# A change to a kernel

A Trainium2 kernel in raw Bass for eight cores. Each change is traced through the code before it is run; then its result is given, and at the end why.

## The inputs

From the reference program:

~~~python
kernel_name = 'mk_early_fusion_d2_tok_img768_r4_0912c6'
~~~

The reference program's inputs, by name, type and shape, before any split over the cores:

~~~text
x: float32 [32, 3, 64, 64]
txt: float32 [32, 77, 192]
L0_tok_W: float32 [192, 768]
L0_tok_b: float32 [192]
L0_attn_qkv_weight: float32 [576, 192]
L0_attn_qkv_bias: float32 [576]
L0_attn_proj_weight: float32 [192, 192]
L0_attn_proj_bias: float32 [192]
L0_ffn_gate_w: float32 [8, 192]
L0_ffn_shared_gate: float32 [2, 768, 192]
L0_ffn_shared_up: float32 [2, 768, 192]
L0_ffn_shared_down: float32 [2, 192, 768]
L0_ffn_routed_gate: float32 [8, 768, 192]
L0_ffn_routed_up: float32 [8, 768, 192]
L0_ffn_routed_down: float32 [8, 192, 768]
L1_attn_W_in: float32 [192, 1548]
L1_attn_conv_w: float32 [4, 1548]
L1_attn_theta_raw: float32 [1, 1, 12, 64, 1]
L1_attn_w_int_raw: float32 [1, 1, 6, 2, 64, 1]
L1_attn_decay_slopes: float32 [12]
L1_attn_score_scale: float32 [12]
L1_attn_score_bias: float32 [12]
L1_attn_phase_scale: float32 [12]
L1_attn_gated_norm_weight: float32 [1536]
L1_attn_W_readout: float32 [12, 128, 384]
L1_attn_W_gate: float32 [192, 1536]
L1_attn_W_out: float32 [2304, 192]
L1_ffn_ln1_g: float32 [192]
L1_ffn_ln1_b: float32 [192]
L1_ffn_qkv_w: float32 [576, 192]
L1_ffn_proj_w: float32 [192, 192]
L1_ffn_proj_b: float32 [192]
L1_ffn_ln2_g: float32 [192]
L1_ffn_ln2_b: float32 [192]
L1_ffn_gate_w: float32 [8, 192]
L1_ffn_gate_b: float32 [8]
L1_ffn_w1: float32 [8, 768, 192]
L1_ffn_b1: float32 [8, 768]
L1_ffn_w2: float32 [8, 192, 768]
L1_ffn_b2: float32 [8, 192]
~~~

## The kernel

This version passes the check below. Parts that the changes do not touch are left out, as marked.

~~~python
from contextlib import ExitStack, contextmanager
import numpy as np
import concourse.bass as bass
from concourse import mybir
F32 = mybir.dt.float32
BF16 = mybir.dt.bfloat16
I32 = mybir.dt.int32
ALU = mybir.AluOpType
ACT = mybir.ActivationFunctionType
X = mybir.AxisListType.X
NCORES = 8
BALL, NP_, NTXT, D = 32, 16, 77, 192
B = BALL // NCORES
L = NP_ + NTXT
T = B * L
TP = 124
TPG = 3
SPG = 4
GT = TP * TPG
G = T // GT
NTILE = T // TP
D1 = D - 128
KP = 768
HEADS, HD = 12, 16
HID, NE = 768, 8
IC = HID // 128
assert GT == SPG * L and G * GT == T and G == 1
class Core:
    def __init__(self, nc, ctx):
        self.nc = nc
        self.cleared = []
        self.stored = nc.alloc_semaphore("stored")
        self.H = self.sb(ctx, "H", [TP, NTILE * D])
        self.x0 = self.sb(ctx, "x0", [128, T])
        self.x1 = self.sb(ctx, "x1", [128, T])
        self.gmax = self.sb(ctx, "gmax", [128, 2])
        self.wmax = self.sb(ctx, "wmax", [128, 2])
        self.ident = self.sb(ctx, "ident", [128, 128])
        self.ones_row = self.sb(ctx, "ones_row", [1, 128])
        self.eps5 = self.sb(ctx, "eps5", [128, 1])
        self.eps6 = self.sb(ctx, "eps6", [128, 1])
        self.kbd = self.sb(ctx, "kbd", [128, HEADS // 4, SPG, 4, L])
        self.vo = self.sb(ctx, "vo", [L, SPG, HEADS, HD + 1])
        self.PS = ctx.enter_context(nc.psum_tensor("PS", [128, 8, 512], F32))
    def sb(self, ctx, name, shape, dt=F32):
        return ctx.enter_context(self.nc.sbuf_tensor(name, shape, dt))
    def keep_busy(self, pe, count):
        unit = self.ident[:, :].bitcast(BF16)
        for _ in range(count):
            pe.matmul(self.PS[:, 7, 0:256], unit[:, 0:128], unit[:, :], start=True, stop=True)
    def sem(self, ctx, name):
        self.sems.append(self.nc.alloc_semaphore(name))
        return self.sems[-1]
    @contextmanager
    def phase(self):
        self.sems = []
        with ExitStack() as ctx:
            yield ctx
        for sem in self.sems:
            self.nc.gpsimd.sem_clear(sem)
        self.nc.extend_free_semaphores([sem.num for sem in self.cleared])
        self.cleared = self.sems
# ... lines 63 to 65 left out
NST = NTT + NPT
# ... lines 67 to 72 left out
def embed(k, a, loads, mw, aw):
    nc = k.nc
    KC = KP // 128
    with k.phase() as ctx:
# ... lines 77 to 81 left out
        st = k.sb(ctx, "em_st", [128, NST + NTILE, 6])
        mv = k.sb(ctx, "em_mv", [128, NST + NTILE, 2])
        sd, rs, nb = (k.sb(ctx, "em_" + n, [128, NST + NTILE]) for n in ("sd", "rs", "nb"))
        xt = k.sb(ctx, "em_xt", [TP, NTILE, D])
# ... lines 86 to 93 left out
        stats = k.sem(ctx, "em_stats")
        aggr = [k.sem(ctx, f"em_aggr{g}") for g in range(4)]
# ... lines 96 to 101 left out
        turned = k.sem(ctx, "em_turned")
# ... lines 103 to 113 left out
        with nc.Block() as block:
            @block.sync
            def _(sp):
# ... lines 117 to 136 left out
            def _(po):
                po.memset(k.kbd[:, :, :, :, :], 0.0)
                for u in range(SPG):
                    po.memset(k.vo[:, u, :, HD:HD + 1], 1.0)
            @block.vector
            def _(v):
# ... lines 143 to 149 left out
                done = {"stats": 0, "halved": 0}
# ... lines 151 to 203 left out
            def _(pe):
# ... lines 205 to 229 left out
            def _(act):
                setup_scalar(act)
                def root(g):
                    lo, hi, p = groups[g]
                    act.wait_ge(aggr[g], hi - lo)
                    act.activation(sd[0:p, lo:hi], mv[0:p, lo:hi, 1], ACT.Sqrt, bias=k.eps5[0:p, :]).then_inc(sd_ready[g], 1)
                def sizes(g):
                    lo, hi, p = groups[g]
                    act.wait_ge(rs_ready[g], 1)
                    for x in range(lo, hi):
                        act.activation(size_of(g, slice(x - lo, x - lo + 1))[:, 0, :], tok[0:p, x, :], ACT.Abs,
                                       scale=rs[0:p, x:x + 1], bias=nb[0:p, x:x + 1]).then_inc(normed[g], 1)
# ... lines 242 to 246 left out
                for m in range(NPT):
                    act.wait_ge(mm, m + 1)
                    act.activation(tok[:, NTT + m, :], k.PS[:, m, 0:D], ACT.Copy).then_inc(ev, 1)
                sizes(TEXT1)
                root(IMAGE)
                root(OWN)
                sizes(IMAGE)
# ... lines 254 to 264 stand in the diff
        self.stats = k.sem(ctx, tag + "stats")
        self.aggr = k.sem(ctx, tag + "aggr")
        self.sd_ready = k.sem(ctx, tag + "sd_ready")
        self.rs_ready = k.sem(ctx, tag + "rs_ready")
# ... lines 269 to 289 stand in the diff
        for t in range(NTILE):
            dst = self.xt[:, t, :] if self.keep is None else self.keep[:, t * D:(t + 1) * D]
            v.tensor_scalar(dst, src[:, t * D:(t + 1) * D], mv[:, t * 2:t * 2 + 1],
                            self.rs[:, t:t + 1], ALU.subtract, ALU.mult).then_inc(self.xt_ready, 1)
    def tensor(self, pe):
        k = self.k
        for j in range(NTILE):
            pe.wait_ge(self.xt_ready, j + 1)
# ... lines 298 to 338 stand in the diff
    WQK = 2 * NC * 128
# ... lines 340 to 342 left out
    with k.phase() as ctx:
        w0, w1, p0, p1 = aw.w0, aw.w1, aw.p0, aw.p1
# ... lines 345 to 353 left out
        sm = k.sb(ctx, tag + "sm", [128, 16])
# ... lines 355 to 366 stand in the diff
            if count > 0:
                e.wait_ge(s[sem], count)
        def ready(e):
            e.wait_ge(aw.w_in, 16 * len(aw.loads))
# ... lines 371 to 378 left out
        with nc.Block() as block:
            @block.sync
            def _(sp):
                if inner:
                    inner.load(sp)
                if sync_work:
                    sync_work(sp)
            @block.gpsimd
            def _(po):
                po.memset(oT1[D1:128, :], 0.0).then_inc(s["rows_set"], 1)
                po.wait_ge(s["rows_set"], 1)
                po.memset(oT1[D1:D1 + 1, :], 1.0).then_inc(s["ones_set"], 1)
                po.wait_ge(s["ones_set"], 1)
                if pool_work:
                    if smooth:
                        po.wait_ge(s["smoothed"], 4)
                    pool_work(po)
            @block.vector
            def _(v):
# ... lines 398 to 403 stand in the diff
                        v.tensor_scalar(sm[0:n, 6 + c:7 + c], sm[0:n, 6 + c:7 + c], -0.65, None, ALU.mult).then_inc(s["smooth_sum"], 1)
                    v.wait_ge(s["smooth_sum"], 2)
                    for c, n in enumerate((128, D1)):
                        v.scalar_tensor_tensor(sm[0:n, 8 + c:9 + c], sm[0:n, 4 + c:5 + c], 0.35, sm[0:n, 6 + c:7 + c],
                                               ALU.mult, ALU.add).then_inc(s["smooth_sum"], 1)
# ... lines 409 to 423 left out
                def keep_k(c):
                    v.wait_ge(s["k_mm"], c + 1)
                    for j in (2, 3):
                        r = slice(32 * j, 32 * j + 32)
                        src = k.PS[r, KB[c], 0:GT].rearrange("p (s l) -> p s l", s=SPG)
# ... lines 429 to 458 left out
                normalise(SPG - 1)
# ... lines 460 to 472 stand in the diff
                        for q, src in ((0, k.gmax), (2, k.wmax)):
                            act.activation(sm[0:n, 4 + q + c:5 + q + c], src[0:n, c:c + 1], ACT.Ln).then_inc(s["smooth_ln"], 1)
                    act.wait_ge(s["smooth_sum"], 4)
                    for c, n in enumerate((128, D1)):
                        act.activation(sm[0:n, 10 + c:11 + c], sm[0:n, 8 + c:9 + c], ACT.Exp).then_inc(s["smooth_exp"], 1)
# ... lines 478 to 483 left out
                def keep_k(c):
                    act.wait_ge(s["k_mm"], c + 1)
                    for j in (0, 1):
                        r = slice(32 * j, 32 * j + 32)
                        src = k.PS[r, KB[c], 0:GT].rearrange("p (s l) -> p s l", s=SPG)
# ... lines 489 to 511 left out
                        turned_out(n // NC - 2)
# ... lines 513 to 522 stand in the diff
                ready(pe)
                def q_or_k(half, c):
                    wc = slice((half * NC + c) * 128, (half * NC + c + 1) * 128)
                    y = k.PS[:, (SB, KB)[half][c], 0:GT]
                    pe.matmul(y, w0[:, wc], k.x0[:, :], start=True, stop=False)
                    pe.matmul(y, w1[:, wc], k.x1[:, :], start=False, stop=True).then_inc(s[("q_mm", "k_mm")[half]], 1)
# ... lines 529 to 596 left out
class ExpertBuffers:
    def __init__(self, k, ctx, tag, up, down, n_up, gate, gate_b=None):
        self.up, self.down, self.n_up = up, down, n_up
        self.xh = k.sb(ctx, tag + "xh", [128, T], BF16)
        self.xl = k.sb(ctx, tag + "xl", [128, T], BF16)
        self.xr = k.sb(ctx, tag + "xr", [128, T], BF16)
        self.f0 = k.sb(ctx, tag + "f0", [128, SLOTS, n_up])
        self.f1 = k.sb(ctx, tag + "f1", [128, SLOTS, n_up])
        self.fd = k.sb(ctx, tag + "fd", [128, SLOTS, IC * D])
        self.ul, self.rl = (k.sb(ctx, tag + n, [128, SLOTS, n_up], BF16) for n in ("ul", "rl"))
        self.dl = k.sb(ctx, tag + "dl", [128, SLOTS, IC * D], BF16)
        self.w_in = [nc_sem(k, tag + f"w_in{h}") for h in range(SLOTS)]
        self.up_low = nc_sem(k, tag + "up_low")
        self.down_low = nc_sem(k, tag + "down_low")
        self.gate, self.gate_b = gate, gate_b
        self.g0 = k.sb(ctx, tag + "g0", [128, NE])
        self.g1 = k.sb(ctx, tag + "g1", [D1, NE])
        self.gbias = k.sb(ctx, tag + "gbias", [TP, NE])
        self.gate_in = nc_sem(k, tag + "gate_in")
        self.n_gate = 2 + (gate_b is not None)
# ... lines 617 to 622 left out
    def load(self, sp, e):
        h = e % SLOTS
        for dst, src in ((self.f0[:, h, :], self.up[e, 0:128, :]),
                         (self.f1[0:D1, h, :], self.up[e, 128:D, :]),
                         (self.f1[D1:2 * D1, h, :], self.up[e, 128:D, :]),
                         (self.fd[:, h, :].rearrange("p (c n) -> p c n", n=D),
                          self.down[e].rearrange("(c p) n -> p c n", p=128))):
            sp.dma_start(dst, src).then_inc(self.w_in[h], 16)
    def high(self, full, h, cols):
        return full[:, h, cols].bitcast(BF16)[:, 1::2]
    def low(self, po, e):
# ... lines 634 to 636 left out
        po.tensor_tensor(self.ul[:, h, :], self.f0[:, h, :], self.high(self.f0, h, every), ALU.subtract)
        po.tensor_tensor(self.rl[:, h, :], self.f1[:, h, :], self.high(self.f1, h, every), ALU.subtract).then_inc(self.up_low, 1)
        po.tensor_tensor(self.dl[:, h, :], self.fd[:, h, :], self.high(self.fd, h, slice(0, IC * D)), ALU.subtract).then_inc(self.down_low, 1)
# ... lines 640 to 647 stand in the diff
            k.sb(ctx, tag + n, [TP, NTILE, NE]) for n in ("lg", "pr", "key", "cand", "oh1", "oh2", "rank"))
# ... lines 649 to 654 left out
        self.x_high = k.sem(ctx, tag + "x_high")
        self.x_low = k.sem(ctx, tag + "x_low")
        self.done = 0
# ... lines 658 to 669 left out
    def load(self, sp):
        if self.b2 is not None:
            sp.dma_start(self.b2s[:, :, :], self.b2).then_inc(self.b2_in, 16)
    def logits(self, pe):
        k, eb = self.k, self.eb
# ... lines 675 to 691 left out
        pe.matmul(self.k.PS[0:TP, self.BANK, 0:D], self.cwT[:, :], self.b2s[:, t, :], start=True, stop=True).then_inc(self.b_mm, 1)
# ... lines 693 to 700 stand in the diff
        act.wait_ge(self.shifted, 1)
        act.activation(self.pr[:, :, :], self.pr[:, :, :], ACT.Exp).then_inc(self.exp_ready, 1)
    def turned_weights(self, act):
        act.wait_ge(self.cw_turned, 1)
        act.activation(self.cwT[:, :], self.k.PS[0:NTILE * NE, self.BANK, 0:TP], ACT.Copy).then_inc(self.cwT_ready, 1)
    def after(self, v, ins):
        self.done += 1
        ins.then_inc(self.step, 1)
        v.wait_ge(self.step, self.done)
    def shift(self, v):
        k, eb, lg = self.k, self.eb, self.lg
        for e in range(NE):
            ins = v.memset(self.rank[:, :, e], float(NE - e))
# ... lines 714 to 721 stand in the diff
            v.wait_ge(eb.gate_in, 16 * eb.n_gate)
            self.after(v, v.tensor_tensor(lg[:, :, :], lg[:, :, :], eb.gbias[:, :].unsqueeze(1).to_broadcast([TP, NTILE, NE]), ALU.add))
        self.after(v, v.tensor_reduce(self.r1[:, 0, :], lg[:, :, :], X, ALU.max))
        v.tensor_tensor(self.pr[:, :, :], lg[:, :, :], self.over(0), ALU.subtract).then_inc(self.shifted, 1)
# ... lines 726 to 731 left out
    def best(self, v, n):
        cand, oh = self.cand, (self.oh1, self.oh2)[n]
        src = self.pr if self.on_softmax else self.lg
        if n == 1:
            self.after(v, v.scalar_tensor_tensor(self.key[:, :, :], self.oh1[:, :, :], -1e30, src[:, :, :], ALU.mult, ALU.add))
            src = self.key
# ... lines 738 to 742 left out
    def weights(self, v):
# ... lines 744 to 751 left out
        if self.b2 is not None:
            v.sem_inc(self.cw_ready, 1)
    def add_biases(self, v, t):
# ... lines 755 to 761 stand in the diff
    LAG = 2
    NB = 3
    NCW = cw.shape[1] // NTILE
    GATE = (0, 1)
    UP = (2, 3) if gated else (0, 1, 2)
# ... lines 767 to 784 stand in the diff
        act_ready = k.sem(ctx, tag + "act_ready")
        hf_ready = k.sem(ctx, tag + "hf_ready")
        hi_ready = k.sem(ctx, tag + "hi_ready")
# ... lines 788 to 793 stand in the diff
        with nc.Block() as block:
            @block.sync
            def _(sp):
                norm.load(sp)
                router.load(sp)
                if b1 is not None:
                    sp.dma_start(b1s[:, :], b1).then_inc(b1_in, 16)
                for e in range(SLOTS, n_exp):
                    sp.wait_ge(down_mm, (e - SLOTS + 1) * IC)
# ... lines 803 to 808 stand in the diff
                    po.tensor_tensor(k.H[:, :], k.H[:, :], src[:, :], ALU.add).then_inc(added, 1)
                for e in range(SLOTS, n_exp):
                    eb.low(po, e)
                if pool_more:
                    pool_more(po)
            @block.tensor
            def _(pe):
                def first(e, c):
                    n = e * IC + c
                    h = e % SLOTS
                    if n == 0:
                        pe.wait_ge(router.x_high, 2)
                        pe.wait_ge(router.x_low, 2)
                    if c == 0:
                        pe.wait_ge(eb.w_in[h], 16 * eb.N_LOADS * (e // SLOTS + 1))
# ... lines 824 to 830 stand in the diff
                        y = k.PS[:, GATE[n % 2], 0:GT] if q < NQ - 1 else up_bank(n)
                        pe.matmul(y, uh, xh[:, :], start=True, stop=False)
                        pe.matmul(y, uh, xl[:, :], start=False, stop=False)
# ... lines 834 to 837 left out
                def second(e, c):
# ... lines 839 to 845 left out
                    for j in range(TPG):
                        if c == 0:
                            after(pe, y_added, (e - 2) * TPG + (2, 2, 3)[j])
                        y = down_tile(e, j)
                        t = slice(j * TP, (j + 1) * TP)
# ... lines 851 to 859 stand in the diff
                    first(e, c)
                    if b2 is not None and e == 1 and c < IC - 1:
# ... lines 862 to 867 left out
                for e, c in steps[-LAG:]:
# ... lines 869 to 877 stand in the diff
                act.preload_act_table(ACT.Silu if gated else ACT.Gelu)
                for e in range(n_exp):
                    for c in range(IC):
# ... lines 881 to 885 left out
                        else:
                            act.activation(up_bank(n), up_bank(n), ACT.Gelu,
                                           bias=b1s[:, e * IC + c:e * IC + c + 1]).then_inc(hf_ready, 1)
                        if b2 is not None and n == IC:
                            router.turned_weights(act)
# ... lines 891 to 900 stand in the diff
                        v.wait_ge(router.b_added, j + 1)
                    r = k.H[:, j * D:(j + 1) * D]
                    v.scalar_tensor_tensor(r, down_tile(e, j), cw[:, j * NCW + e:j * NCW + e + 1], r,
                                           ALU.mult, ALU.add).then_inc(y_added, 1)
                norm.vector(v)
                router.shift(v)
                for e in range(n_exp):
                    for c in range(IC):
# ... lines 909 to 923 left out
                        after(v, down_mm, n - NB + 1)
                        v.tensor_tensor(lo[:, c % NB, :], up_bank(n), hi[:, c % NB, :], ALU.subtract).then_inc(lo_ready, 1)
                        if e > 0 and 2 <= c < 2 + TPG:
# ... lines 927 to 932 stand in the diff
NZ = 1 + NKC + 2 * NQC
# ... lines 934 to 942 left out
class MixerWeights:
    def __init__(self, k, ctx, tag, a):
        sb = lambda n, shape: k.sb(ctx, tag + n, shape)
        self.wi0 = sb("wi0", [128, NWI * 128])
        self.wi1 = sb("wi1", [128, NWI * 128])
# ... lines 948 to 951 left out
        self.wo = sb("wo", [128, 3 * NKC, D])
# ... lines 953 to 971 left out
        for dst, src in self.small_loads:
            sp.dma_start(dst, src).then_inc(self.small_in, 16)
    def load_part(self, sp, part):
        for dst, src in (self.readout_loads, self.out_loads, self.in_loads, self.gate_loads)[part]:
            sp.dma_start(dst, src).then_inc(self.readout_in if part == 0 else self.w_in, 16)
    def scale(self, po):
# ... lines 978 to 987 left out
TH, WINT, PSC, TMP, PSA, STH, CBIAS, NSTH = range(8)
def mixer_setup(k, ctx, mw):
    par, hp, tw = mw.par, mw.hp, mw.tw
    s = {n: k.sem(ctx, "mm_" + n) for n in ("par_a", "par_v", "tw_a", "par_ready", "tw_ready")}
    def scalar(act):
        act.wait_ge(mw.small_in, 16 * len(mw.small_loads))
        act.activation(par[:, TH, :], par[:, TH, :], ACT.Sigmoid).then_inc(s["par_a"], 1)
        act.activation(par[:, PSA, :], par[:, PSC, :], ACT.Abs).then_inc(s["par_a"], 1)
        act.activation(par[:, STH, :], par[:, PSC, :], ACT.Sign).then_inc(s["par_a"], 1)
        act.activation(hp[:, 3:4], hp[:, 2:3], ACT.Abs).then_inc(s["tw_a"], 1)
        act.preload_act_table_set("natural_log_exp_and_others")
        act.activation(par[:, WINT, :], par[:, WINT, :], ACT.Exp).then_inc(s["par_a"], 1)
        act.wait_ge(s["tw_a"], 1)
        act.activation(hp[:, 4:5], hp[:, 3:4], ACT.Exp, scale=-1.0).then_inc(s["tw_a"], 1)
        act.wait_ge(s["tw_a"], 2)
        act.activation(hp[:, 5:6], hp[:, 4:5], ACT.Ln, bias=1.0).then_inc(s["par_a"], 1)
        act.wait_ge(s["tw_ready"], 1)
        act.activation(tw[:, :], tw[:, :], ACT.Exp, scale=hp[:, 7:8]).then_inc(s["tw_a"], 1)
        act.wait_ge(s["par_ready"], 2)
    def vector(v):
# ... lines 1008 to 1022 left out
        v.tensor_scalar(par[:, CBIAS, :], par[:, TH, :], -1.0, float(np.pi / 2), ALU.mult, ALU.add).then_inc(s["par_ready"], 1)
        v.wait_ge(s["par_v"], 6)
# ... lines 1025 to 1031 stand in the diff
    with k.phase() as ctx:
        wi0, wi1, wg0, wg1, wr, wo, cwt = mw.wi0, mw.wi1, mw.wg0, mw.wg1, mw.wr, mw.wo, mw.cwt
        par, hp, tw, ones, mean = mw.par, mw.hp, mw.tw, mw.ones, mw.mean
        sb = lambda n, *shape: k.sb(ctx, tag + n, [128, *shape])
# ... lines 1036 to 1041 left out
        yg = sb("yg", NKC, 2, GT)
# ... lines 1043 to 1045 left out
        sq = sb("sq", 2, 2, GT)
        z0, st, sa, pw, pd, iv = (sb(n, L) for n in ("z0", "st", "sa", "pw", "pd", "iv"))
# ... lines 1048 to 1060 stand in the diff
        CB = (0, 1, 6, 7, 0, 1, 6, 7, 0, 1, 6, 7, 6)
        CBPREV = tuple(max((j for j in range(i) if CB[j] == CB[i]), default=-1) for i in range(NZ))
# ... lines 1063 to 1065 left out
        WB, RT, RO, SS, RB, OB = 2, 3, (0, 4), 7, 2, (6, 3)
        out_tile = lambda j: k.PS[0:TP, OB[j // 2], (j % 2) * D:(j % 2 + 1) * D]
# ... lines 1068 to 1078 left out
        def after(e, sem, count):
            if count > 0:
                e.wait_ge(s[sem], count)
        def loaded(e):
            e.wait_ge(mw.w_in, 16 * len(mw.loads))
        with nc.Block() as block:
# ... lines 1085 to 1093 stand in the diff
                    after(pe, "z_taken", CBPREV[PLACE[m]] + 1)
                    if m == 0:
# ... lines 1096 to 1112 left out
                def spread(c, what):
# ... lines 1114 to 1147 left out
                def spread_scale():
                    pe.wait_ge(s["rs_ready"], 1)
                    for j in range(NTILE):
# ... lines 1151 to 1166 stand in the diff
                gate(0)
                conv(4)
# ... lines 1169 to 1192 left out
                for c in range(NKC):
# ... lines 1194 to 1202 left out
                    if c + 2 < NKC:
                        spread(c + 2, 1)
# ... lines 1205 to 1218 stand in the diff
                    act.activation(zdst(m), conv_out(m), ACT.Copy, scale=cwt[:, m, KS - 1:KS]).then_inc(s["tap_a"], 1)
# ... lines 1220 to 1243 left out
                def trig(c):
# ... lines 1245 to 1250 left out
                    act.activation(cs[:, c % 2, 1, :], r[:, c, :], ACT.Sin, scale=par[:, NSTH, c:c + 1],
                                   bias=par[:, STH, c:c + 1]).then_inc(s["trig_ready"], 1)
# ... lines 1253 to 1260 left out
                def keep(c, q):
# ... lines 1262 to 1325 left out
                for c in range(NKC):
# ... lines 1327 to 1343 left out
                    keep(c, 1)
                    if c == LAST:
                        tanh(0)
# ... lines 1347 to 1355 stand in the diff
                    n = 1 if m == 0 else SPG
# ... lines 1357 to 1421 left out
                def gated(c):
# ... lines 1423 to 1430 left out
                    v.tensor_tensor(yg[:, c, :, :], yg[:, c, :, :], rb.unsqueeze(1).to_broadcast([128, 2, GT]), ALU.mult).then_inc(s["gs_ready"], 1)
                    v.tensor_tensor(gr[:, c, :], gr[:, c, :], rb, ALU.mult).then_inc(s["gs_ready"], 1)
                def values(c):
                    v.wait_ge(s["th_ready"], 2 * c + 1)
                    v.scalar_tensor_tensor(yg[:, c, :, :], yg[:, c, :, :], 1.0, zz[:, c, :, :], ALU.add, ALU.mult).then_inc(s["y_ready"], 1)
                    v.wait_ge(s["th_ready"], 2 * c + 2)
                    v.scalar_tensor_tensor(gr[:, c, :], gr[:, c, :], 1.0, yr[:, c, :], ALU.add, ALU.mult).then_inc(s["y_ready"], 1)
# ... lines 1438 to 1454 left out
                v.tensor_reduce(ms[0:TP, :], k.PS[0:TP, SS, 400:400 + NKC * NTILE].rearrange("p (c j) -> p j c", j=NTILE),
                                X, ALU.add).then_inc(s["ms_ready"], 1)
                v.wait_ge(s["rt_ready"], 1)
                v.reciprocal(rs[0:TP, :], rt[0:TP, :]).then_inc(s["rs_ready"], 1)
                scaled(0)
                for c in range(NKC):
# ... lines 1461 to 1470 stand in the diff
                    po.wait_ge(s["az_ready"], c + 1)
                    po.tensor_scalar(dd[:, c, :], dd[:, c, :], par[:, TMP, c:c + 1], -1.0, ALU.mult, ALU.add).then_inc(s["d_ready"], 1)
                def refine(c):
                    po.wait_ge(s["r_ready"], c + 1)
                    po.tensor_tensor(dd[:, c, :], dd[:, c, :], r[:, c, :], ALU.mult).then_inc(s["e_ready"], 1)
                    po.wait_ge(s["e_ready"], 2 * c + 1)
                    po.tensor_scalar(dd[:, c, :], dd[:, c, :], 1.0, 2.0, ALU.mult, ALU.add).then_inc(s["e_ready"], 1)
                    po.wait_ge(s["e_ready"], 2 * c + 2)
                    po.tensor_tensor(r[:, c, :], dd[:, c, :], r[:, c, :], ALU.mult).then_inc(s["inv_ready"], 1)
                for c in range(NKC):
                    divisor(c)
                for c in range(EARLY):
                    refine(c)
                po.wait_ge(s["h_ready"], NKC)
                po.memset(k.kbd[:, :, :, :, :], 0.0)
def program(nc, a, out):
# ... lines 1487 to 1492 stand in the diff
            aw = AttentionWeights(k, part, "at1_", a["at1_w"], a["at1_proj"])
            def first_loads(sp):
                aw.load(sp)
            def expert_loads(sp):
                eb.load_gate(sp)
                for e in range(SLOTS):
                    eb.load(sp, e)
            def first_low(po):
# ... lines 1501 to 1534 stand in the diff
    def heads32(w):
# ... lines 1536 to 1628 left out
    for core in range(NCORES):
# ... lines 1630 to 1638 left out
~~~

## The check

Each version is built for the chip and then run in the instruction-level simulator with its race detector on. The run must end, and the outputs must be finite and agree with the reference within bounds. A version can fail by a data race, a semaphore race, a deadlock, NaN or inf, wrong values, a read of memory that it has not written, or a refusal by the build. The simulator fills memory that was never written with NaN and refuses most reads of bytes that still belong to an earlier tile.

## Change 1, to the kernel above

~~~diff
--- before.py
+++ after.py
@@ -254,11 +254,20 @@
                 act.wait_ge(x_turned, 1)
                 act.activation(k.x0[:, :], k.PS[:, 6, 0:GT], ACT.Copy)
                 act.activation(k.x1[0:D1, :], k.PS[0:D1, 7, 0:GT], ACT.Copy)
-class Norm:
-    def __init__(self, k, ctx, tag, src, xt, keep=None, gain=None):
-        self.k, self.src, self.xt, self.keep, self.gain = k, src, xt, keep, gain
+class Spread:
+    def __init__(self, k, ctx, tag):
         self.st = k.sb(ctx, tag + "st", [TP, NTILE * 6])
         self.mv = k.sb(ctx, tag + "mv", [TP, NTILE * 2])
+    def sums(self, v, src, t):
+        return v.bn_stats(self.st[:, t * 6:(t + 1) * 6], src[:, t * D:(t + 1) * D])
+    def aggregate(self, v, t):
+        return v.bn_aggr(self.mv[:, t * 2:t * 2 + 2], self.st[:, t * 6:t * 6 + 6])
+class Norm:
+    def __init__(self, k, ctx, tag, src, xt, keep=None, gain=None, spread=None):
+        self.k, self.src, self.xt, self.keep, self.gain = k, src, xt, keep, gain
+        self.known = spread is not None
+        self.spread = spread if self.known else Spread(k, ctx, tag)
+        self.st, self.mv = self.spread.st, self.spread.mv
         self.sd = k.sb(ctx, tag + "sd", [TP, NTILE])
         self.rs = k.sb(ctx, tag + "rs", [TP, NTILE])
         self.gb = k.sb(ctx, tag + "gb", [128, 4])
@@ -269,21 +278,23 @@
         self.xt_ready = k.sem(ctx, tag + "xt_ready")
         self.turned = k.sem(ctx, tag + "turned")
         self.gb_in = k.sem(ctx, tag + "gb_in")
-        self.x_ready = k.sem(ctx, tag + "x_ready")
+        self.x0_ready = k.sem(ctx, tag + "x0_ready")
+        self.x1_ready = k.sem(ctx, tag + "x1_ready")
     def load(self, sp):
         if self.gain:
             for n, ap in enumerate(self.gain):
                 sp.dma_start(self.gb[0:128, n:n + 1], ap[0:128, :]).then_inc(self.gb_in, 16)
                 sp.dma_start(self.gb[0:D1, n + 2:n + 3], ap[128:D, :]).then_inc(self.gb_in, 16)
     def vector(self, v, wait=None):
-        st, mv, src = self.st, self.mv, self.src
-        if wait is not None:
-            v.wait_ge(wait, NTILE)
-        for t in range(NTILE):
-            v.bn_stats(st[:, t * 6:(t + 1) * 6], src[:, t * D:(t + 1) * D]).then_inc(self.stats, 1)
-        v.wait_ge(self.stats, NTILE)
-        for t in range(NTILE):
-            v.bn_aggr(mv[:, t * 2:t * 2 + 2], st[:, t * 6:t * 6 + 6]).then_inc(self.aggr, 1)
+        mv, src = self.mv, self.src
+        if not self.known:
+            for t in range(NTILE):
+                if wait is not None:
+                    v.wait_ge(wait, t + 1)
+                self.spread.sums(v, src, t).then_inc(self.stats, 1)
+            for t in range(NTILE):
+                v.wait_ge(self.stats, t + 1)
+                self.spread.aggregate(v, t).then_inc(self.aggr, 1)
         v.wait_ge(self.sd_ready, 1)
         v.reciprocal(self.rs[:, :], self.sd[:, :]).then_inc(self.rs_ready, 1)
         v.wait_ge(self.rs_ready, 1)
@@ -298,41 +309,48 @@
             pe.transpose(k.PS[:, 0, j * TP:(j + 1) * TP], self.xt[:, j, 0:128], k.ident[0:TP, 0:TP])
             ins = pe.transpose(k.PS[0:D1, 1, j * TP:(j + 1) * TP], self.xt[:, j, 128:D], k.ident[0:TP, 0:TP])
         ins.then_inc(self.turned, 1)
-        k.keep_busy(pe, 8)
+        k.keep_busy(pe, 5)
         self.done(pe)
     def root(self, act):
-        act.wait_ge(self.aggr, NTILE)
+        if not self.known:
+            act.wait_ge(self.aggr, NTILE)
         act.activation(self.sd[:, :], self.mv[:, :].rearrange("p (t s) -> p t s", s=2)[:, :, 1], ACT.Sqrt,
                        bias=self.k.eps5[0:TP, :]).then_inc(self.sd_ready, 1)
-    def scalar(self, act):
+    def rows_a(self, act):
         k, gb = self.k, self.gb
-        self.root(act)
         if self.gain:
             act.wait_ge(self.gb_in, 64)
         act.wait_ge(self.turned, 1)
-        for c, (dst, n) in enumerate(((k.x0, 128), (k.x1, D1))):
-            if self.gain:
-                ins = act.activation(dst[0:n, :], k.PS[0:n, c, 0:GT], ACT.Identity,
-                                     scale=gb[0:n, 2 * c:2 * c + 1], bias=gb[0:n, 2 * c + 1:2 * c + 2])
-            else:
-                ins = act.activation(dst[0:n, :], k.PS[0:n, c, 0:GT], ACT.Copy)
-            ins.then_inc(self.x_ready, 1)
+        if self.gain:
+            act.activation(k.x0[:, :], k.PS[:, 0, 0:GT], ACT.Identity, scale=gb[:, 0:1], bias=gb[:, 1:2]).then_inc(self.x0_ready, 1)
+        else:
+            act.activation(k.x0[:, :], k.PS[:, 0, 0:GT], ACT.Copy).then_inc(self.x0_ready, 1)
+    def rows_b(self, v):
+        k, gb = self.k, self.gb
+        if self.gain:
+            v.wait_ge(self.gb_in, 64)
+        v.wait_ge(self.turned, 1)
+        if self.gain:
+            v.tensor_scalar(k.x1[0:D1, :], k.PS[0:D1, 1, 0:GT], gb[0:D1, 2:3], gb[0:D1, 3:4], ALU.mult, ALU.add).then_inc(self.x1_ready, 1)
+        else:
+            v.tensor_copy(k.x1[0:D1, :], k.PS[0:D1, 1, 0:GT]).then_inc(self.x1_ready, 1)
     def done(self, e):
-        e.wait_ge(self.x_ready, 2)
+        e.wait_ge(self.x0_ready, 1)
+        e.wait_ge(self.x1_ready, 1)
 class AttentionWeights:
-    def __init__(self, k, ctx, tag, w, proj):
+    def __init__(self, k, ctx, tag, w, proj, home=None):
         cols = w.shape[1]
-        self.w0 = k.sb(ctx, tag + "w0", [128, cols])
-        self.w1 = k.sb(ctx, tag + "w1", [128, cols])
-        self.p0 = k.sb(ctx, tag + "p0", [128, D])
-        self.p1 = k.sb(ctx, tag + "p1", [128, D])
+        if home is None:
+            home = [k.sb(ctx, tag + n, [128, cols + D]) for n in ("wp0", "wp1")]
+        self.w0, self.p0 = home[0][:, 0:cols], home[0][:, cols:cols + D]
+        self.w1, self.p1 = home[1][:, 0:cols], home[1][:, cols:cols + D]
         self.loads = [(self.w0[:, :], w[0:128, :]), (self.w1[:, :], w[128:256, :]), (self.p0[:, :], proj[0:128, :]),
                       (self.p1[:, :], proj[128:256, :])]
         self.w_in = nc_sem(k, tag + "w_in")
     def load(self, sp):
         for dst, src in self.loads:
             sp.dma_start(dst, src).then_inc(self.w_in, 16)
-def attention(k, tag, resid, aw, smooth=False, sync_work=None, pool_work=None, twice=None):
+def attention(k, tag, resid, aw, spread, smooth=False, sync_work=None, pool_work=None, twice=None):
     nc = k.nc
     NC = HEADS // 4
     NU = SPG * NC
@@ -355,12 +373,12 @@
         outer = inner = None
         if twice:
             rows = qT[0:TP, 0:2, :].rearrange("p a n -> p (a n)")[:, 0:NTILE * D].rearrange("p (t d) -> p t d", d=D)
-            outer = Norm(k, ctx, tag + "no_", k.H, None, keep=resid)
+            outer = Norm(k, ctx, tag + "no_", k.H, None, keep=resid, spread=spread)
             inner = Norm(k, ctx, tag + "ni_", resid, rows, gain=twice)
         names = ("smooth_ln", "smooth_sum", "smooth_exp", "smooth_cs", "smooth_inv", "smoothed",
                  "q_mm", "k_mm", "q_ev", "k_ev_a", "k_ev_v", "v_mm", "v_ev", "s_mm", "mx_ready",
                  "s_free", "p_ready", "p_turned", "pt_ready", "o_mm", "rz_ready", "o_ready", "o_turned", "ot_ready",
-                 "y_mm", "rows_set", "ones_set")
+                 "y_mm", "y_added", "stats", "rows_set", "ones_set")
         s = {n: k.sem(ctx, tag + n) for n in names}
         SB, KB, TB, TO, OB = (0, 1, 2), (3, 4, 5), (4, 5), 3, (6, 7)
         def after(e, sem, count):
@@ -398,6 +416,8 @@
                 if inner:
                     outer.vector(v)
                     inner.vector(v, wait=outer.xt_ready)
+                    inner.rows_b(v)
+                    inner.done(v)
                 if smooth:
                     v.wait_ge(s["smooth_ln"], 4)
                     for c, n in enumerate((128, D1)):
@@ -460,13 +480,17 @@
                 for j in range(TPG):
                     v.wait_ge(s["y_mm"], j + 1)
                     r = resid[:, j * D:(j + 1) * D]
-                    v.tensor_tensor(r, k.PS[0:TP, SB[j], 0:D], r, ALU.add)
+                    v.tensor_tensor(r, k.PS[0:TP, SB[j], 0:D], r, ALU.add).then_inc(s["y_added"], 1)
+                    v.wait_ge(s["y_added"], j + 1)
+                    spread.sums(v, resid, j).then_inc(s["stats"], 1)
+                    v.wait_ge(s["stats"], j + 1)
+                    spread.aggregate(v, j)
             @block.scalar
             def _(act):
                 if inner:
-                    act.preload_act_table(ACT.Sqrt)
                     outer.root(act)
-                    inner.scalar(act)
+                    inner.root(act)
+                    inner.rows_a(act)
                 if smooth:
                     act.preload_act_table_set("natural_log_exp_and_others")
                     for c, n in enumerate((128, D1)):
@@ -513,10 +537,11 @@
                 turned_p(NU - 1)
                 turned_out(SPG - 2)
                 turned_out(SPG - 1)
+                act.preload_act_table(ACT.Sqrt)
             @block.tensor
             def _(pe):
                 if inner:
-                    k.keep_busy(pe, 52)
+                    k.keep_busy(pe, 30)
                     inner.tensor(pe)
                 else:
                     k.keep_busy(pe, 36)
@@ -640,8 +665,8 @@
 def nc_sem(k, name):
     return k.nc.alloc_semaphore(name)
 class Router:
-    def __init__(self, k, ctx, tag, cw, on_softmax, eb, b2=None, n_cols=NE):
-        self.k, self.cw, self.on_softmax, self.eb, self.b2 = k, cw, on_softmax, eb, b2
+    def __init__(self, k, ctx, tag, cw, on_softmax, eb, norm, b2=None, n_cols=NE):
+        self.k, self.cw, self.on_softmax, self.eb, self.norm, self.b2 = k, cw, on_softmax, eb, norm, b2
         self.cwv = cw[:, :].rearrange("p (t e) -> p t e", e=n_cols)
         self.n_cols = n_cols
         self.lg, self.pr, self.key, self.cand, self.oh1, self.oh2, self.rank = (
@@ -693,8 +718,8 @@
     def scalar(self, act):
         k, eb = self.k, self.eb
         act.activation(eb.xh[:, :], k.x0[:, :], ACT.Copy).then_inc(self.x_high, 1)
+        act.wait_ge(self.norm.x1_ready, 1)
         act.activation(eb.xr[0:D1, :], k.x1[0:D1, :], ACT.Copy).then_inc(self.x_high, 1)
-        act.preload_act_table(ACT.Exp)
         act.wait_ge(self.l_mm, 1)
         act.activation(self.lg[:, :, :], k.PS[0:TP, self.BANK, 0:NTILE * NE].rearrange("p (t e) -> p t e", e=NE),
                        ACT.Copy).then_inc(self.l_ready, 1)
@@ -714,8 +739,11 @@
         self.after(v, ins)
         if self.n_cols > NE:
             self.after(v, v.memset(self.cwv[:, :, NE:self.n_cols], 0.5))
+        self.norm.rows_b(v)
+        v.wait_ge(self.x_high, 1)
+        v.tensor_tensor(eb.xl[:, :], k.x0[:, :], eb.xh[:, :], ALU.subtract).then_inc(self.x_low, 1)
+        self.norm.done(v)
         v.wait_ge(self.x_high, 2)
-        v.tensor_tensor(eb.xl[:, :], k.x0[:, :], eb.xh[:, :], ALU.subtract).then_inc(self.x_low, 1)
         v.tensor_tensor(eb.xr[D1:2 * D1, :], k.x1[0:D1, :], eb.xr[0:D1, :], ALU.subtract).then_inc(self.x_low, 1)
         v.wait_ge(self.l_ready, 1)
         if eb.gate_b is not None:
@@ -755,7 +783,7 @@
         v.wait_ge(self.b_mm, t + 1)
         r = self.k.H[:, t * D:(t + 1) * D]
         v.tensor_tensor(r, self.k.PS[0:TP, self.BANK, 0:D], r, ALU.add).then_inc(self.b_added, 1)
-def experts(k, tag, cw, n_exp, eb, gated, on_softmax, src, gain=None, add_in=False, b1=None, b2=None, sync_more=None,
+def experts(k, tag, cw, n_exp, eb, gated, on_softmax, src, spread, out=None, gain=None, add_in=False, b1=None, b2=None, sync_more=None,
             pool_more=None):
     nc = k.nc
     NQ = 2 if gated else 1
@@ -767,18 +795,18 @@
     DOWN = ((4, 5), (6, 7 if gated else 3))
     assert IC % NB == 0
     def up_bank(n):
-        return k.PS[:, UP[n % len(UP)], 0:GT]
+        return k.PS[:, 6 if gated and n == 2 else UP[n % len(UP)], 0:GT]
     def down_tile(e, j):
         return k.PS[0:TP, DOWN[e % 2][j // 2], (j % 2) * D:(j % 2 + 1) * D]
     with k.phase() as ctx:
         xh, xl, xr, f0, f1, fd, ul, rl, dl = eb.xh, eb.xl, eb.xr, eb.f0, eb.f1, eb.fd, eb.ul, eb.rl, eb.dl
-        router = Router(k, ctx, tag + "rt_", cw, on_softmax, eb, b2, NCW)
         b1s = k.sb(ctx, tag + "b1s", [128, n_exp * IC])
         sg = k.sb(ctx, tag + "sg", [128, 2, GT])
         hi = k.sb(ctx, tag + "hi", [128, NB, GT], BF16)
         lo = k.sb(ctx, tag + "lo", [128, NB, GT], BF16)
         norm = Norm(k, ctx, tag + "n_", src, sg[0:TP, :, :].rearrange("p a n -> p (a n)")[:, 0:NTILE * D].rearrange("p (t d) -> p t d", d=D),
-                    gain=gain)
+                    gain=gain, spread=spread)
+        router = Router(k, ctx, tag + "rt_", cw, on_softmax, eb, norm, b2, NCW)
         added = k.sem(ctx, tag + "added")
         b1_in = k.sem(ctx, tag + "b1_in")
         up_mm = k.sem(ctx, tag + "up_mm")
@@ -788,6 +816,8 @@
         lo_ready = k.sem(ctx, tag + "lo_ready")
         down_mm = k.sem(ctx, tag + "down_mm")
         y_added = k.sem(ctx, tag + "y_added")
+        tile_mm = k.sem(ctx, tag + "tile_mm")
+        stats = k.sem(ctx, tag + "stats")
         def after(e, sem, count):
             if count > 0:
                 e.wait_ge(sem, count)
@@ -803,6 +833,11 @@
                     eb.load(sp, e)
                     if sync_more and 4 <= e < 8:
                         sync_more(sp, e - 4)
+                if out is not None:
+                    for j in (0, 2):
+                        sp.wait_ge(y_added, (n_exp - 1) * TPG + j + 1)
+                        sp.dma_start(out[:, j, :], k.H[:, j * D:(j + 1) * D]).then_inc(k.stored, 16)
+                    sp.wait_ge(k.stored, 16 * TPG)
             @block.gpsimd
             def _(po):
                 if add_in:
@@ -824,7 +859,8 @@
                         pe.wait_ge(eb.up_low, e + 1)
                     if gated:
                         after(pe, act_ready, n - 1)
-                    after(pe, lo_ready, n - len(UP) + 1)
+                    if not (gated and n == 2):
+                        after(pe, lo_ready, n - len(UP) + 1)
                     for q in range(NQ):
                         w = slice(q * HID + c * 128, q * HID + (c + 1) * 128)
                         uh, rh = eb.high(f0, h, w), eb.high(f1, h, w)
@@ -851,9 +887,12 @@
                         pe.matmul(y, hi[:, c % NB, t], dh, start=(c == 0 and j != 1), stop=False)
                         pe.matmul(y, hi[:, c % NB, t], dl[:, h, w], start=False, stop=False)
                         ins = pe.matmul(y, lo[:, c % NB, t], dh, start=False, stop=(c == IC - 1 and j != 0))
-                    ins.then_inc(down_mm, 1)
+                        if n == n_exp * IC - 1:
+                            ins.then_inc(tile_mm, 1)
+                    if n < n_exp * IC - 1:
+                        ins.then_inc(down_mm, 1)
                 steps = [(e, c) for e in range(n_exp) for c in range(IC)]
-                k.keep_busy(pe, 28)
+                k.keep_busy(pe, 12)
                 norm.tensor(pe)
                 router.logits(pe)
                 for n, (e, c) in enumerate(steps):
@@ -869,9 +908,10 @@
                     second(e, c)
             @block.scalar
             def _(act):
-                act.preload_act_table(ACT.Sqrt)
-                norm.scalar(act)
-                norm.done(act)
+                norm.root(act)
+                act.preload_act_table(ACT.Exp)
+                norm.rows_a(act)
+                act.wait_ge(norm.x0_ready, 1)
                 router.scalar(act)
                 if b1 is not None:
                     act.wait_ge(b1_in, 16)
@@ -891,10 +931,18 @@
                         act.wait_ge(hf_ready, n + 1)
                         after(act, down_mm, n - NB + 1)
                         act.activation(hi[:, c % NB, :], up_bank(n), ACT.Copy).then_inc(hi_ready, 1)
+                if out is None:
+                    act.preload_act_table(ACT.Sqrt)
+                else:
+                    act.wait_ge(y_added, (n_exp - 1) * TPG + 2)
+                    act.dma_start(out[:, 1, :], k.H[:, D:2 * D]).then_inc(k.stored, 16)
             @block.vector
             def _(v):
                 def add(e, j):
-                    v.wait_ge(down_mm, (e + 1) * IC)
+                    if e < n_exp - 1:
+                        v.wait_ge(down_mm, (e + 1) * IC)
+                    else:
+                        v.wait_ge(tile_mm, (2, 2, 3)[j])
                     if add_in and e == 0 and j == 0:
                         v.wait_ge(added, 1)
                     if b2 is not None and e == 1:
@@ -927,6 +975,15 @@
                             add(e - 1, c - 2)
                 for j in range(TPG):
                     add(n_exp - 1, j)
+                    if out is None and j > 0:
+                        v.wait_ge(y_added, (n_exp - 1) * TPG + j)
+                        spread.sums(v, k.H, j - 1).then_inc(stats, 1)
+                if out is None:
+                    v.wait_ge(y_added, n_exp * TPG)
+                    spread.sums(v, k.H, TPG - 1).then_inc(stats, 1)
+                    for j in range(TPG):
+                        v.wait_ge(stats, j + 1)
+                        spread.aggregate(v, j)
 KH, KQ, HH = 12, 6, 64
 NKC = KH // 2
 NQC = KQ // 2
@@ -1025,7 +1082,7 @@
         v.tensor_scalar(par[:, STH, :], par[:, NSTH, :], -1.0, None, ALU.mult).then_inc(s["par_ready"], 1)
         v.tensor_scalar(par[:, TMP, :], par[:, PSA, :], -1.0, None, ALU.mult)
     return scalar, vector
-def memory_mixer(k, tag, mw):
+def memory_mixer(k, tag, mw, spread, sync_work):
     nc = k.nc
     NWO = 3 * NKC
     LAST = NKC - 1
@@ -1048,13 +1105,14 @@
         wk = sb("wk", 2, L)
         ms, rt, rs = (sb(n, NTILE) for n in ("ms", "rt", "rs"))
         yr, gr = dd, r
-        norm = Norm(k, ctx, tag + "n_", k.H, yg[0:TP, 0, :, :].rearrange("p a n -> p (a n)")[:, 0:NTILE * D].rearrange("p (t d) -> p t d", d=D))
+        norm = Norm(k, ctx, tag + "n_", k.H, yg[0:TP, 0, :, :].rearrange("p a n -> p (a n)")[:, 0:NTILE * D].rearrange("p (t d) -> p t d", d=D),
+                    spread=spread)
         gt = k.kbd[:, :, :, :, :].rearrange("p c s j l -> p (c s j l)").rearrange("p (c i n) -> p c i n", c=NKC, i=2)
         names = ("sel_in", "z_mm", "tap_a", "tap_v", "z_taken", "z0_ready", "z_ready", "q_ready", "az_ready", "d_ready",
                  "sp_a", "sp_ready", "sp_v", "den_v", "wk_set", "wk_ready", "r_a", "r_ready", "e_ready", "inv_ready", "late_v",
                  "late_ready", "w_mm", "rt_mm", "trig_ready", "zw_ready", "aw_ready", "rot_ready", "run_v", "prod_ready", "f_ready",
                  "g_mm", "g_ready", "h_ready", "sq_ready", "ssq_mm", "ms_ready", "rt_ready", "rs_ready", "rsb_mm", "ro_mm", "kept",
-                 "gs_ready", "th_ready", "y_ready", "wo_mm")
+                 "gs_ready", "th_ready", "y_ready", "tile_mm", "h_added", "stats")
         s = {n: k.sem(ctx, tag + n) for n in names}
         ORDER = (1, 2, 3, 4, 5, 0, 6, 7, 8, 9, 10, 11, 12)
         PLACE = {m: i for i, m in enumerate(ORDER)}
@@ -1085,9 +1143,11 @@
             @block.sync
             def _(sp):
                 sp.dma_start(sel[:, :, :, :], mw.sel_dram).then_inc(s["sel_in"], 16)
+                sp.wait_ge(s["z_mm"], NZ)
+                sync_work(sp)
             @block.tensor
             def _(pe):
-                k.keep_busy(pe, 28)
+                k.keep_busy(pe, 10)
                 norm.tensor(pe)
                 loaded(pe)
                 def conv(m):
@@ -1151,16 +1211,14 @@
                         ins = pe.matmul(k.PS[:, RB, j * TP:(j + 1) * TP], rs[0:TP, j:j + 1].to_broadcast([TP, 128]),
                                         k.ident[0:TP, 0:TP], start=True, stop=True)
                     ins.then_inc(s["rsb_mm"], 1)
-                def out_product(c, q):
-                    if c == 0 and q == 0:
+                def out_product(n, j):
+                    c, q = divmod(n, 3)
+                    if n == 0 and j == 0:
                         pe.wait_ge(s["run_v"], 2 * NKC)
                     pe.wait_ge(s["y_ready"], 2 * c + (1, 1, 2)[q])
-                    n = 3 * c + q
-                    for j in range(TPG):
-                        t = slice(j * TP, (j + 1) * TP)
-                        y = yg[:, c, q, t] if q < 2 else gr[:, c, t]
-                        ins = pe.matmul(out_tile(j), y, wo[:, n, :], start=(n == 0 and j != 1), stop=(n == NWO - 1 and j != 0))
-                    ins.then_inc(s["wo_mm"], 1)
+                    t = slice(j * TP, (j + 1) * TP)
+                    y = yg[:, c, q, t] if q < 2 else gr[:, c, t]
+                    return pe.matmul(out_tile(j), y, wo[:, n, :], start=(n == 0 and j != 1), stop=(n == NWO - 1 and j != 0))
                 conv(1)
                 conv(2)
                 conv(3)
@@ -1205,14 +1263,18 @@
                     if c < LAST:
                         squares(c)
                 k.keep_busy(pe, 24)
-                for c in range(NKC):
-                    for q in range(3):
-                        out_product(c, q)
+                for n in range(NWO - 6):
+                    for j in range(TPG):
+                        out_product(n, j)
+                for j in range(TPG):
+                    for n in range(NWO - 6, NWO):
+                        ins = out_product(n, j)
+                    ins.then_inc(s["tile_mm"], 1)
             @block.scalar
             def _(act):
-                act.preload_act_table(ACT.Sqrt)
-                norm.scalar(act)
+                norm.root(act)
                 act.preload_act_table(ACT.Silu)
+                norm.rows_a(act)
                 loaded(act)
                 def tap(m):
                     act.wait_ge(s["z_mm"], PLACE[m] + 1)
@@ -1347,9 +1409,11 @@
                     keep(c, 2)
                 for c in range(1, NKC):
                     tanh(c)
+                act.preload_act_table(ACT.Sqrt)
             @block.vector
             def _(v):
                 norm.vector(v)
+                norm.rows_b(v)
                 loaded(v)
                 v.memset(wk[:, 1, 0:1], 0.0).then_inc(s["wk_set"], 1)
                 def taps(m):
@@ -1461,10 +1525,14 @@
                     if c + 1 < NKC:
                         scaled(c + 1)
                     values(c)
-                v.wait_ge(s["wo_mm"], NWO)
                 for j in range(TPG):
+                    v.wait_ge(s["tile_mm"], (2, 2, 3)[j])
                     h = k.H[:, j * D:(j + 1) * D]
-                    v.scalar_tensor_tensor(h, out_tile(j), rs[0:TP, j:j + 1], h, ALU.mult, ALU.add)
+                    v.scalar_tensor_tensor(h, out_tile(j), rs[0:TP, j:j + 1], h, ALU.mult, ALU.add).then_inc(s["h_added"], 1)
+                    v.wait_ge(s["h_added"], j + 1)
+                    spread.sums(v, k.H, j).then_inc(s["stats"], 1)
+                    v.wait_ge(s["stats"], j + 1)
+                    spread.aggregate(v, j)
             @block.gpsimd
             def _(po):
                 def divisor(c):
@@ -1487,6 +1555,7 @@
     with ExitStack() as ctx:
         k = Core(nc, ctx)
         mw = MixerWeights(k, ctx, "mm_", a)
+        spread = Spread(k, ctx, "rows_")
         with ExitStack() as part:
             eb = ExpertBuffers(k, part, "ex1_", a["ex1_up"], a["ex1_down"], 2 * HID, a["rt1_gate"])
             cw = k.sb(part, "cw1", [TP, NTILE * (NE + 2)])
@@ -1501,34 +1570,24 @@
                 for e in range(SLOTS):
                     eb.low(po, e)
             embed(k, a, first_loads, mw, aw)
-            attention(k, "at1_", k.H, aw, smooth=True, sync_work=expert_loads, pool_work=first_low)
-            experts(k, "ex1_", cw, NE + 2, eb, True, True, k.H, sync_more=mw.load_part, pool_more=mw.scale)
-        memory_mixer(k, "mm_", mw)
+            attention(k, "at1_", k.H, aw, spread, smooth=True, sync_work=expert_loads, pool_work=first_low)
+            experts(k, "ex1_", cw, NE + 2, eb, True, True, k.H, spread, sync_more=mw.load_part, pool_more=mw.scale)
+        aw = AttentionWeights(k, None, "at2_", a["at2_w"], a["at2_proj"], home=(mw.wi0, mw.wi1))
+        memory_mixer(k, "mm_", mw, spread, aw.load)
         with ExitStack() as part:
             k.Zr = k.sb(part, "Zr", [TP, NTILE * D])
-            aw = AttentionWeights(k, part, "at2_", a["at2_w"], a["at2_proj"])
             eb = ExpertBuffers(k, part, "ex2_", a["ex2_up"], a["ex2_down"], HID, a["rt2_gate"], a["rt2_gate_b"])
             cw = k.sb(part, "cw2", [TP, NTILE * NE])
             def second_loads(sp):
-                aw.load(sp)
                 eb.load_gate(sp)
                 for e in range(SLOTS):
                     eb.load(sp, e)
             def second_low(po):
                 for e in range(SLOTS):
                     eb.low(po, e)
-            attention(k, "at2_", k.Zr, aw, sync_work=second_loads, pool_work=second_low, twice=(a["ln1_g"], a["ln1_b"]))
-            experts(k, "ex2_", cw, NE, eb, False, False, k.Zr, gain=(a["ln2_g"], a["ln2_b"]), add_in=True, b1=a["ex2_b1"], b2=a["ex2_b2"])
-        store(k, out)
-def store(k, out):
-    nc = k.nc
-    with k.phase() as ctx:
-        with nc.Block() as block:
-            @block.sync
-            def _(sp):
-                sp.dma_start(out.rearrange("b l d -> (b l) d").rearrange("(t p) d -> p t d", p=TP),
-                             k.H[:, :].rearrange("p (t d) -> p t d", d=D)).then_inc(k.stored, 16)
-                sp.wait_ge(k.stored, 16)
+            attention(k, "at2_", k.Zr, aw, spread, sync_work=second_loads, pool_work=second_low, twice=(a["ln1_g"], a["ln1_b"]))
+            experts(k, "ex2_", cw, NE, eb, False, False, k.Zr, spread,
+                    out=out.rearrange("b l d -> (b l) d").rearrange("(t p) d -> p t d", p=TP), gain=(a["ln2_g"], a["ln2_b"]), add_in=True, b1=a["ex2_b1"], b2=a["ex2_b2"])
 def layout(x):
     def col(v, n=1):
         return v.reshape(-1, n)
~~~

### Trace

1. The diff, hunk by hunk.
   - Norm: a `Spread` class takes over `st`/`mv`. `Norm` may receive a known one. `x_ready` splits into `x0_ready`/`x1_ready`. `scalar` splits into `rows_a` (ScalarE, PSUM bank 0 to x0) and `rows_b` (VectorE, bank 1 to x1).
   - `AttentionWeights`: w and p become slices of two buffers, optionally a given `home`.
   - `attention`: row statistics at the tail, semaphores `y_added` and `stats`, Sqrt preload moved to the end of the phase before.
   - `Router`: takes `norm`, and the VectorE order in `shift` changes.
   - `experts`: `up_bank(2)` moves to bank 6 when gated, the last step counts `tile_mm`, output goes out per tile, statistics follow.
   - `memory_mixer`: out product regrouped, `wo_mm` becomes `tile_mm`, statistics follow, SP loads the second attention's weights after `z_mm`.
   - `program`: one `Spread`, at2 weights in `wi0`/`wi1`, `store` removed.

2. Is the known `mv` always that of the right rows?
   - at1 ends with `spread.sums(v, resid, j)` on H, and ex1 normalises H.
   - ex1 (`out is None`) ends with sums of H, and the mixer normalises H. The mixer ends with sums of H, and `outer` normalises H.
   - at2 ends with sums of Zr, and ex2 has `src` = Zr. `inner` has its own Spread because none is passed.
   - ex2's `add_in` changes H, not Zr. All four chains match.
   - The last `aggregate` has no increment, so the next phase's ScalarE read depends on the Block boundary. The embed phase's increment-less `act.activation(k.x0[:, :], ...)`, read by VectorE in the next phase, depends on the same boundary in a passing version.

3. Statistics inside a phase.
   - Attention, j=0: the add increments `y_added` to 1, wait 1, sums, `stats` 1, wait 1, aggregate. j=2 uses 3 and 3.
   - ex1, n_exp=10: j=1 waits 27+1, which is tile 0's add, then sums tile 0. After the loop, `n_exp * TPG` = 30, then tile 2. Aggregates wait 1, 2, 3.
   - Could overwriting `mv` pass the earlier readers? `root` on ScalarE increments `sd_ready`, which VectorE waits for. VectorE's own reads increment `xt_ready`, which TensorE needs before every matmul that VectorE later waits for. Closed.

4. `inner.vector(v, wait=outer.xt_ready)`: trip t waits t+1, and tile t of Zr is written by the increment numbered t+1. Aggregation waits `stats` t+1, and `inner.root` waits `aggr` 3. The count closes.

5. `rows_a`/`rows_b`.
   - ScalarE reads bank 0 and VectorE bank 1, both after `turned`; TensorE's `keep_busy` writes only bank 7. No shared bank.
   - TensorE continues past `done(pe)` only with both rows ready, so bank 0 or 1 is not overwritten early.
   - `gb_in` gets 4 DMAs of 16, and both engines wait 64.
   - The `tensor_scalar` has one PSUM input and two `[64,1]` fp32 scalars, which the Trainium skill's Vector engine page allows.

6. Does the router form a cycle?
   - ScalarE: root, rows_a, wait x0, xh (`x_high` 1), wait `x1_ready`, xr (2).
   - VectorE: norm.vector, memsets, rows_b, wait `x_high` 1, xl, done, wait 2, xr lower half.
   - rows_b needs `turned`, which needs VectorE's earlier `xt_ready`, and with a gain also `gb_in`, which SP's DMAs raise. No cycle.
   - `x_high` rises on ScalarE only, xh first; xl reads x0 behind the xh that follows `x0_ready`. The xr subtract reads x1 and `xr[0:D1]` after 2. TensorE's waits of 2 on both semaphores still match.

7. Bank 6 for n=2.
   - Gated `UP` is (2,3) and `DOWN` ((4,5),(6,7)), so bank 6 is first a down tile in expert 1.
   - The skipped wait was `lo_ready` 1, which guarded bank 2; n=2 no longer writes bank 2. n=3 waits `lo_ready` 2 for bank 3; n=4 waits 3 for bank 2.
   - GATE bank 0 at n=2 keeps `act_ready` 1.
   - Did `sg[:, 0]` lean on the removed wait? ScalarE at n=1 waits `hf_ready` 2 before hi, so it reaches n=2 after VectorE used sg for n=0.
   - The down matmul of n=6 comes after lo of n=6 through a left-out wait. In-order VectorE puts the read of `up_bank(2)` before that.
   - `Router.BANK` is left out. In the ungated call banks 0 to 6 are taken by UP, DOWN and (6,3), which points to 7. A use of bank 6 for logits would also be behind ScalarE's logits copy, which precedes `act_ready` 1.

8. Last expert step.
   - `down_mm` now ends at n_exp*IC-1. The largest ScalarE and VectorE wait is n-NB+1 = n_exp*IC-3. SP's is (n_exp-SLOTS)*IC. `add` for earlier experts waits at most (n_exp-1)*IC. None needs the missing increment.
   - `tile_mm` waits are (2,2,3): tiles 0 and 1 share a bank, so VectorE reads it only after both, while TensorE writes tile 2's other bank.

9. Output DMAs, ex2 with n_exp=8.
   - SP waits 22, stores tile 0, waits 24, stores tile 2. ScalarE waits 23 and stores tile 1.
   - `stored` gets 3*16 and SP waits 48, the full total, so no partial fill can meet it. The GpSimd and bias adds to H precede those adds through `added` and VectorE. Shapes are [124,192] on both sides.

10. Mixer out product.
   - n=0..11 loops over j, then for each j n=12..17.
   - The start is at n=0 on j=0 and j=2 only, so tile 1 finds clear bits and overwrites, as the PSUM page describes. All of tile 1's later matmuls add.
   - The stop for bank 6 is j=1, n=17, before `tile_mm` 2; bank 3 gives 3.
   - y_ready waits reach 12, all raised by `values` before VectorE's first `tile_mm` wait. No cycle. `run_v` is still waited for at the first product.

11. at2 weights in `wi0`/`wi1`.
   - SP waits `z_mm` 13 = NZ, the total that conv's increments reach, since taps wait PLACE+1. `wi` serves the conv matmuls; their bodies are left out.
   - Width: WQK is 768; with a value block of 192 and D 192 it is 1152 columns, against NWI*128 with NWI left out. With one block for each of 13 conv outputs it is 1664.
   - Attention's `ready` waits `w_in` 64, and `second_loads` no longer loads again. `mw` lives in the outer stack, so its bytes stay.
   - The late-bound `aw` in `first_loads` is used before it is reassigned.

12. Activation tables. Sqrt is preloaded at the end of at1, ex1, mixer and at2, each directly before a phase beginning with `root`. Exp precedes the router's Exp, and Copy and Identity are filler functions. Space grows by about 96 bytes a partition and loses the at2 buffers.

13. Weighing. No fault found. The riskiest new access is the DMA into `wi0`/`wi1` during the mixer, closed by `sp.wait_ge(s["z_mm"], NZ)`; next is bank 6 at n=2, closed by its first down use only in expert 1. Left-out conv and gated lines carry the remaining doubt. The forecast is a pass.

Verdict before the run: it passes the check (chance of passing: 85 in 100).

### Result

The version passed the check.

## Why change 1 passed

A near version failed with a data race:

~~~text
PsumBankConflict: PSUM bank conflict (core 0): DVE READ(PS) and the earlier PE WRITE(PS) both use PSUM bank 6, partitions 0-31, and nothing orders them: the earlier instruction is PE instruction #1414 and engine DVE is only synchronized with PE instructions through #1411.
Prior Instruction I-2553 :  PE Matmult out=[dt.float32@PS_set+3264:[[4096, 124], [1, 192]]] in=[dt.bfloat16@ex1_fd_set+1921:[[6912, 128], [2, 192]], dt.bfloat16@ex1_lo_set+868:[[1116, 128], [1, 124]]] start_tensor_calc=False stop_tensor_calc=True tile_size=(128, 128) tile_position=(0, 0)  update:S[ex1_tile_mm]++1
[cut]
~~~

From that version to this one:

~~~diff
--- before.py
+++ after.py
@@ -943,5 +943,5 @@
                         v.wait_ge(down_mm, (e + 1) * IC)
                     else:
-                        v.wait_ge(tile_mm, j + 1)
+                        v.wait_ge(tile_mm, (2, 2, 3)[j])
                     if add_in and e == 0 and j == 0:
                         v.wait_ge(added, 1)
@@ -1527,5 +1527,5 @@
                     values(c)
                 for j in range(TPG):
-                    v.wait_ge(s["tile_mm"], j + 1)
+                    v.wait_ge(s["tile_mm"], (2, 2, 3)[j])
                     h = k.H[:, j * D:(j + 1) * D]
                     v.scalar_tensor_tensor(h, out_tile(j), rs[0:TP, j:j + 1], h, ALU.mult, ALU.add).then_inc(s["h_added"], 1)
~~~

The likeliest break is the early evacuation of the last down product. Before the change VectorE waited for `down_mm` (in the mixer `wo_mm`, `NWO`), raised after all three tiles. Now each tile raises `tile_mm`, but `down_tile` and `out_tile` put tiles 0 and 1 in one bank (`j // 2`), at columns 0 and 192.

The line that holds is `v.wait_ge(tile_mm, (2, 2, 3)[j])`: tile 0 is read only after tile 1's last matmul, and tile 2 lies in another bank.

The near version waited `j + 1`. In ex1, expert 9 uses banks (6, 7). With `tile_mm` at 1, VectorE read bank 6 while TensorE could still write tile 1. The message names that write: `PS_set+3264` is 6 * 512 + 192, tile 1, with `update:S[ex1_tile_mm]++1`. PE #1414 is three past #1411, the three matmuls printed for one tile.

The rule is in the message and the Trainium skill's PSUM page: two engines must not touch one bank and quadrant at once, disjoint columns included.

The mixer's wait has the same need, since `OB` is (6, 3). Its failure alone was not run.

On a chip. No chip run of this version is shown, and a pass in the simulator leaves that open.

The trace in hindsight. The forecast was right. Step 8 decided it: "tiles 0 and 1 share a bank, so VectorE reads it only after both". Step 10 gives the mixer's counts, bank 6 at `tile_mm` 2 and bank 3 at 3.



Step 7 rested on the left-out `Router.BANK` (7 was inferred) and a left-out wait before the down matmul. Step 11 guessed `NWI` at 13 blocks and did not have the conv bodies. The pass settles these for the simulator: the at2 weights fit, and bank 6 at n=2 met no conflict. The riskiest access named in step 13, the DMA into `wi0`/`wi1`, was not where the near version failed.

To carry over. When one completion count for a whole PSUM product is split into a count per tile, check which tiles share a bank and quadrant: unless TensorE waits for the read of the first before its next matmul into them, the reader of the first must wait for the last matmul of the product there, even where the columns are disjoint.
